# A change to a kernel

A Trainium2 kernel in raw Bass. Each change is traced through the code before it is run; then its result is given, and at the end why.

## The inputs

From the reference program:

~~~python
kernel_name = 'mk_xattn_ffn_d1_seqx_r8_b61e9e'
~~~

The reference program's inputs, by name, type and shape:

~~~text
x: float32 [64, 128, 128]
ctx_1024: float32 [64, 120, 128]
L0_xattn_wq: float32 [128, 128]
L0_xattn_bq: float32 [128]
L0_xattn_wk: float32 [128, 128]
L0_xattn_bk: float32 [128]
L0_xattn_wv: float32 [128, 128]
L0_xattn_bv: float32 [128]
L0_xattn_wo: float32 [128, 128]
L0_xattn_bo: float32 [128]
L0_ffn_gate_w: float32 [8, 128]
L0_ffn_expert_bias: float32 [8]
L0_ffn_w1: float32 [8, 128, 352]
L0_ffn_w2: float32 [8, 352, 128]
L0_ffn_w3: float32 [8, 128, 352]
~~~

## The kernel

This version passes the check below. Parts that the changes do not touch are left out, as marked.

~~~python
from collections import namedtuple
from contextlib import ExitStack
import concourse.bass as bass
from concourse import mybir
F32 = mybir.dt.float32
F32R = mybir.dt.float32r
BF16 = mybir.dt.bfloat16
I32 = mybir.dt.int32
U32 = mybir.dt.uint32
ALU = mybir.AluOpType
ACT = mybir.ActivationFunctionType
AX = mybir.AxisListType
P = 128
HEADS = 16
EPS = 1e-5
def due(n):
    return not isinstance(n, int) or n > 0
def at(step, i, count, first=0):
    if first <= i < count:
        step(i)
def build(nc, x, ctx_in, wqT, bq, wkT, bk, wvT, bv, woT, bo, gateT, ebias, w1, w2, w3, out):
    B, S, D = x.shape
    K = ctx_in.shape[1]
    DH = D // HEADS
    E, _, HID = w1.shape
    T = B * S
    SCALE = float(DH) ** -0.5
    QUADS, PAIRS, HALVES = B // 4, B // 2, 2 * B
    HC = (HID + P - 1) // P
    CHUNK = [min(P, HID - c * P) for c in range(HC)]
    EARLY = QUADS * 3 // 4
    PART = EARLY, QUADS - EARLY
    T_OF = [4 * S * n for n in PART]
    CAP = [n + P for n in T_OF]
    NT_OF = [2 * n // P + E - 1 for n in T_OF]
    NT, NT0 = sum(NT_OF), NT_OF[0]
    assert NT0 <= P
    SPARE = (E - 1) * P
    ROW = D + 1
    NOWHERE = 4 * T
    VW = 32
# ... lines 42 to 47 left out
    y_dram = [nc.dram_tensor(f"expert_results{i}", [2 * n, D], F32, kind="Internal").ap()
              for i, n in enumerate(T_OF)]
    table_dram = nc.dram_tensor("tile_table", [2, 2, P], I32, kind="Internal").ap()
    with ExitStack() as stack:
# ... lines 52 to 58 left out
        wq_s, wk_s, wv_s, wo_s = (sb(n, [P, D]) for n in ("wq_s", "wk_s", "wv_s", "wo_s"))
        gate_s = sb("gate_s", [P, E])
        bq_s, bk_s, bqs_s = sb("bq_s", [P, 1]), sb("bk_s", [P, 1]), sb("bqs_s", [P, 1])
        bv_s, bo_b, bo_sum, eb_b = sb("bv_s", [P, 1]), sb("bo_b", [P, D]), sb("bo_sum", [P, D]), sb("eb_b", [P, E])
        w1_h, w1_l = sb("w1_h", [P, E * HID], F32R), sb("w1_l", [P, E * HID], F32R)
        w3_h, w3_l = sb("w3_h", [P, E * HID], F32R), sb("w3_l", [P, E * HID], F32R)
        w2_s = sb("w2_s", [P, HC, E * D])
        w_in = sb("w_in", [P, 2, HID])
        ident = sb("ident", [P, P])
        before = sb("before", [P, P], BF16)
# ... lines 69 to 73 left out
        x_s, c_s = sb("x_s", [P, 3, 2 * D]), sb("c_s", [P, 3, 2 * D])
        x2 = sb("x2", [P, B, D])
# ... lines 76 to 79 left out
        xn, xcT = sb("xn", [P, 4, D]), sb("xcT", [P, 2 * P + 2 * K])
        wq_p, wk_p = sb("wq_p", [P, D]), sb("wk_p", [P, D])
# ... lines 82 to 88 left out
        rden, on, onT = sb("rden", [P, 16, 2]), sb("on", [P, 2, D]), sb("onT", [P, 2 * P])
        xn2, xn2T = sb("xn2", [P, 2, 4, D]), sb("xn2T", [P, 4 * P])
# ... lines 91 to 107 left out
        t_exp, t_row = sb("t_exp", [1, 8 + (NT + 3) // 4 * 4], I32), sb("t_row", [1, NT], I32)
        NX = 12
        old_q = qs[:, :, :, :, :, :].rearrange("p r s e b q -> p r (s e b q)").bitcast(F32)
        xs = old_q[:, 2, 0:NX * ROW].rearrange("p (q r) -> p q r", q=NX)
        xsT_h, xsT_l = (qk[:, n, 0:4 * P].rearrange("p (q t) -> p q t", q=4) for n in range(2))
        free = 0
        act = v1[:, free:free + 2 * HID].rearrange("p (h n) -> p h n", h=2)
        free += 2 * HID
        hid = v1[:, free:free + 2 * HID].rearrange("p (h n) -> p h n", h=2)
        free += 2 * HID
        hidT = v1[:, free:free + 2 * HC * P].rearrange("p (h c t) -> p h c t", h=2, c=HC)
        free += 2 * HC * P
        y_s = v1[:, free:free + 4 * D].rearrange("p (q d) -> p q d", q=4)
        LG, YB = 4, 4
# ... lines 122 to 131 stand in the diff
        spare_r, linked, spaced = sem("spare_r"), sem("linked"), sem("spaced")
        weights_h, weights_l = sem("weights_h"), sem("weights_l")
        piece_in = [sem(f"piece_in{n}") for n in range(2)]
        ATTENTION = ("stats1 var1 eps1 mean1 rstd1 shift1 xn xbo T T_e qk qh ql kh kl v v_e S max mT nm_e ST exp PV "
                     "U back rden on onT onT_e O x2 stats2 var2 eps2 mean2 rstd2 shift2 xn2 xn2T xn2T_e logits "
# ... lines 137 to 140 left out
        qk_out, nm_out, nm_in = sem("qk_out"), sem("nm_out"), sem("nm_in")
        stacked_q, stacked_k = sem("stacked_q"), sem("stacked_k")
        scat = [sem(f"scat{n}") for n in range(4)]
        table, ended, padded, pad_rows = sem("table"), sem("ended"), sem("padded"), sem("pad_rows")
        counted, table_out = sem("counted"), sem("table_out")
        EXPERTS = "xT xT_h xT_l h act hid hT hT_e y y_e".split()
        f = namedtuple("Experts", EXPERTS)(*[sem("f_" + n) for n in EXPERTS])
        tile_in = [sem(f"tile_in{n}") for n in range(NX)]
# ... lines 149 to 155 left out
        def piece(n):
            e = n // 2
            cols = slice(e * HID, e * HID + HID)
            return (w1, w1_h[:, cols], w1_l[:, cols], e) if n % 2 == 0 else (w3, w3_h[:, cols], w3_l[:, cols], e)
        def tile(step, t):
            if 0 <= t < NT:
                step(t, t % 4)
        def three_passes(eng, out, lhs, rhs, **where):
            (lh, ll), (rh, rl) = lhs, rhs
            eng.matmul(out, lh, rh, start=True, stop=False, **where)
            eng.matmul(out, lh, rl, start=False, stop=False, **where)
            return eng.matmul(out, ll, rh, start=False, stop=True, **where)
# ... lines 168 to 170 left out
        def _(eng):
            def load_x(p):
# ... lines 173 to 176 left out
            def load_c(p):
# ... lines 178 to 180 left out
            def write_rows(p):
# ... lines 182 to 187 left out
            def stack_q(p):
# ... lines 189 to 192 left out
                for t, cols in enumerate((QH, QL, QH)):
                    for e in range(2):
                        eng.dma_start(qs[4 * e + t:P:8, p % 3, :, e, :, :].rearrange("p s b q -> p s (b q)").bitcast(F32),
                                      parts[e, :, :, cols]).then_inc(stacked_q, 16)
            def stack_k(p):
# ... lines 198 to 201 left out
                for t, cols in enumerate((KH, KH, KL)):
                    eng.dma_start(ks[t:P:4, p % 3, :, :].bitcast(F32), parts[:, :, cols]).then_inc(stacked_k, 16)
            def write_maxima(p):
# ... lines 205 to 208 left out
            def stack_maxima(p):
# ... lines 210 to 213 left out
            def load_piece(n):
# ... lines 215 to 217 left out
            load_x(0)
            load_c(0)
# ... lines 220 to 231 left out
            def later(n):
                if 2 <= n < 2 + HC:
                    h = n - 2
                    eng.dma_start(
                        w2_s[0:CHUNK[h], h, :].rearrange("p (e n) -> p e n", e=E),
                        w2[:, h * P:h * P + CHUNK[h], :].rearrange("e p n -> p e n")).then_inc(ffn_weights, 16)
                if 5 <= n < 5 + E - 1:
                    if n == 5:
                        eng.wait_ge(pad_rows, 2)
# ... lines 241 to 263 stand in the diff
                eng.load(end_rows, ends[0:1, i, :])
                for reg in end_rows:
# ... lines 266 to 277 stand in the diff
            def tiles_ready(i):
                for u in range(4):
                    eng.wait_ge(scat[u], 32 * sum(PART[:i + 1]))
                eng.wait_ge(padded, 16 * E * (i + 1))
                eng.wait_ge(spare_r, 16 * 2 * (E - 1))
                eng.wait_ge(table, 32 * (i + 1))
            def tile_load(t, q):
                i = t >= NT0
                if t == 0: eng.wait_ge(c.ST, HALVES - 8)
                if due(t - NX + 1):
                    eng.wait_ge(f.xT, t - NX + 1)
                    eng.wait_ge(tile_out[q], ((t - NX) // 4 + 1) * 16)
                row = eng.value_load(t_row[0:1, t:t + 1], min_val=0, max_val=E * CAP[i] + SPARE - P)
                eng.dma_start(xs[:, t % NX, :], xs_dram[i][bass.ds(row, P), :]).then_inc(tile_in[t % NX], 16)
            def results_there(i):
                for q in range(4):
                    eng.wait_ge(tile_out[q], 16 * ((sum(NT_OF[:i + 1]) - q + 3) // 4))
            def y_load(n):
                q, i = n % YB, n >= EARLY
                if n < YB: eng.wait_ge(c.ST, HALVES)
                if due(n - YB + 1): eng.wait_ge(total, n - YB + 1)
# ... lines 299 to 310 stand in the diff
                    tiles_ready(1)
                tile(tile_load, t)
                n = t - NT0 - 10
                if n == 0:
# ... lines 315 to 318 left out
            for n in range(EARLY, QUADS):
                y_load(n)
        @block.gpsimd
        def _(eng):
            made = [0]
            def const(ins):
                ins.then_inc(consts, 1)
# ... lines 326 to 328 left out
            const(eng.memset(ident[:, :], 0.0))
            const(eng.affine_select(out=ident[:, :], in_=ident[:, :], compare_op=ALU.not_equal, fill=1.0,
# ... lines 331 to 352 left out
            eng.memset(padding[:, 0:D], 0.0).then_inc(pad_rows, 1)
            eng.memset(padding[:, D:ROW].bitcast(I32), NOWHERE).then_inc(pad_rows, 1)
# ... lines 355 to 376 left out
            def keep_input(p):
# ... lines 378 to 381 left out
                eng.tensor_tensor(x2[:, 2 * p:2 * p + 2, :], x_s[:, p % 3, :].rearrange("p (b d) -> p b d", b=2),
                                  bo_sum[:, :].unsqueeze(1).broadcast_to((P, 2, D)), ALU.add).then_inc(c.xbo, 1)
            def gated_row(b, k):
# ... lines 385 to 390 left out
                eng.tensor_tensor(rows[:, u, k, 0:D], xn2[:, n % 2, u, :],
                                  gates[:, n % 2, u, k:k + 1].broadcast_to((P, D)), ALU.mult).then_inc(c.rows, 1)
            def placed_row(b, k):
                eng.tensor_copy(rows[:, b % 4, k, D:ROW].bitcast(I32), place_of[:, b, k:k + 1]).then_inc(c.placed, 1)
# ... lines 395 to 429 left out
            def results(t, q):
                i = t >= NT0
                eng.wait_ge(f.y_e, t + 1)
                if t < NX: eng.wait_ge(tile_in[t], 16)
# ... lines 434 to 446 left out
            first, sends = 4 * (QUADS - 3), 2 * 4 * 3
# ... lines 448 to 460 left out
        def _(eng):
# ... lines 462 to 471 left out
            eng.tensor_tensor(bo_sum[:, :], bo_b[:, :], m_c[:, 0:D], ALU.add).then_inc(bo_ready, 1)
            def stats1(b):
# ... lines 474 to 477 left out
                eng.bn_stats(st1[:, b % 4, :], x_s[:, p % 3, u * D:u * D + D]).then_inc(c.stats1, 1)
# ... lines 479 to 504 left out
            def denominators(m):
                eng.wait_ge(c.back, m + 1)
                if due(m): eng.wait_ge(c.on, m)
                eng.reciprocal(rden[:, :, :], o_all[:, :, DH:2 * DH + 2:DH + 1]).then_inc(c.rden, 1)
            def divide(m):
                eng.wait_ge(c.rden, m + 1)
                if due(m): eng.wait_ge(c.onT, m)
                eng.tensor_tensor(on[:, :, :].rearrange("p b (t j d) -> p (b t) j d", j=2, d=DH),
                                  o_all[:, :, 0:2 * DH + 2].rearrange("p t (j e) -> p t j e", j=2)[:, :, :, 0:DH],
                                  rden[:, :, :].unsqueeze(3).broadcast_to((P, 16, 2, DH)), ALU.mult).then_inc(c.on, 1)
            def residual(m):
                eng.wait_ge(c.O, m + 1)
                eng.wait_ge(c.xbo, m + 1)
                two = x2[:, 2 * m:2 * m + 2, :].rearrange("p b d -> p (b d)")
                eng.tensor_tensor(two, m_c[:, 0:2 * D], two, ALU.add).then_inc(c.x2, 1)
            def stats2(b):
                eng.wait_ge(c.x2, b // 2 + 1)
                if due(b - 3): eng.wait_ge(c.var2, b - 3)
                settled(eng)
                eng.bn_stats(st2[:, b % 4, :], x2[:, b, :]).then_inc(c.stats2, 1)
# ... lines 525 to 533 left out
            def logit_max(n):
                eng.wait_ge(c.logits, n + 1)
# ... lines 536 to 581 left out
            def gate_sums(n):
                eng.wait_ge(c.gate_w, n + 1)
                if due(4 * n - 4): eng.wait_ge(c.rows, 8 * n - 8)
                eng.tensor_reduce(gates[:, n % 2, :, :], gate_w[:, :, :, :], AX.X, ALU.add).then_inc(c.gates, 1)
            def rank(n):
                h = n % 2
                eng.wait_ge(c.pos, n + 1)
                if due(n): eng.wait_ge(c.row_of, n)
                if due(n - 1): eng.wait_ge(c.place_w, n - 1)
                eng.tensor_tensor(
                    row_of[:, h, :, :], m_b[:, 4 * E:9 * E].rearrange("p (b e) -> p b e", e=E),
                    (second_row[:, :] if n == EARLY else row_of[:, 1 - h, 4, :]).unsqueeze(1).broadcast_to((P, 5, E)),
                    ALU.add).then_inc(c.row_of, 1)
            def place_parts(n):
                h = n % 2
                eng.wait_ge(c.row_of, n + 1)
                if due(n): eng.wait_ge(c.places, n)
                eng.tensor_tensor(place_w[:, :, :, :], chosen[:, h, 0:4, :, :],
                                  row_of[:, h, 0:4, :].unsqueeze(2).broadcast_to((P, 4, 2, E)),
                                  ALU.mult).then_inc(c.place_w, 1)
            def place_sums(n):
                eng.wait_ge(c.place_w, n + 1)
                for u in range(4):
                    if due(n - 1): eng.wait_ge(scat[u], 32 * (n - 1))
                with nc.allow_low_precision(reason="row numbers are whole and below 2**24"):
                    eng.tensor_reduce(places[:, n % 2, :, :], place_w[:, :, :, :], AX.X, ALU.add).then_inc(c.places, 1)
# ... lines 608 to 612 left out
            def link(ins):
                ins.then_inc(linked, 1)
# ... lines 615 to 629 left out
            def tile_rows(i):
                link(eng.tensor_tensor(passes[:, :], tvec[:, :].broadcast_to((P, E)), upto[:, :], ALU.is_ge))
                link(eng.tensor_tensor(skips[:, :], passes[:, :], jump[:, :], ALU.mult))
                sums(skip[:, :], skips[:, :])
                sums(passed[:, :], passes[:, :])
                eng.scalar_tensor_tensor(out=tile_col[:, i, 0:1], in0=tvec[:, :], scalar=float(P),
                                         in1=skip[:, :], op0=ALU.mult, op1=ALU.add).then_inc(counted, 1)
                eng.tensor_scalar(tile_col[:, i, 1:2], passed[:, :], float(E - 1), None, ALU.min).then_inc(counted, 1)
            link(eng.memset(t_exp[:, :], 0))
            for n in range(-6, QUADS - 1):
                at(var2, 4 * n - 4, B)
                at(logit_max, n - 2, QUADS)
                at(var2, 4 * n - 3, B)
                at(logit_shift, n - 2, QUADS)
                at(low_q, 2 * n + 4, PAIRS)
                at(maxima, 8 * n + 10, HALVES)
                at(ex_sum, n - 2, QUADS)
                at(low_k, 2 * n + 4, PAIRS)
                at(clear_queries, 2 * n + 5, 3)
                at(share, n - 2, QUADS)
                at(residual, 2 * n - 1, PAIRS)
                at(maxima, 8 * n + 11, HALVES)
                at(probabilities, n - 2, QUADS)
                at(var1, 4 * n + 14, B)
                at(stats2, 4 * n - 2, B)
                at(bias, n - 2, QUADS)
                at(denominators, 2 * n, PAIRS)
# ... lines 657 to 662 left out
                at(divide, 2 * n, PAIRS)
# ... lines 664 to 673 left out
                at(one_hot, n - 2, QUADS)
# ... lines 675 to 677 left out
                at(rank, n - 2, QUADS)
# ... lines 679 to 681 left out
                at(gate_parts, n - 2, QUADS)
                at(place_parts, n - 2, QUADS)
                at(gate_sums, n - 2, QUADS)
                at(var1, 4 * n + 16, B)
                at(place_sums, n - 2, QUADS)
                at(denominators, 2 * n + 1, PAIRS)
                at(var1, 4 * n + 17, B)
                at(stats1, 4 * n + 18, B)
                at(divide, 2 * n + 1, PAIRS)
                at(maxima, 8 * n + 16, HALVES)
                at(residual, 2 * n, PAIRS)
                at(low_part, n + 1, QUADS)
                at(stats2, 4 * n, B)
                at(stats2, 4 * n + 1, B)
# ... lines 696 to 702 stand in the diff
                if due(t - 1): eng.wait_ge(f.hT, t - 1)
                eng.tensor_tensor(hid[:, h, :], h3_b[h][:, 0:HID], act[:, h, :], ALU.mult).then_inc(f.hid, 1)
            def hidden(t, q):
                h = q % 2
                eng.wait_ge(f.hT, t + 1)
                if due(t - 1): eng.wait_ge(f.y, t - 1)
# ... lines 709 to 715 stand in the diff
            def add_up(n):
                q, whole = n % YB, x2[:, n * LG:n * LG + LG, :]
                eng.wait_ge(y_in[q], (n - q) * 4 + 16)
# ... lines 719 to 729 stand in the diff
                    stats2(B - 3)
                if r == 3:
                    stats2(B - 2)
                    stats2(B - 1)
# ... lines 734 to 736 left out
                for n, first in ((QUADS - 2, 6), (QUADS - 1, 26)):
                    if r == first:
                        logit_max(n)
                        logit_shift(n)
                    if r == first + 2:
                        ex_sum(n)
                        share(n)
                    if r == first + 3:
                        probabilities(n)
                        bias(n)
                    if r in (first + 4, first + 5):
                        b = 4 * n + 2 * (r - first - 4)
                        best(b)
                        best(b + 1)
                    if r in (first + 6, first + 7):
                        b = 4 * n + 2 * (r - first - 6)
                        best_index(b)
                        best_index(b + 1)
                    if r == first + 8:
                        one_hot(n)
                        gate_parts(n)
                    if r == first + 10:
                        rank(n)
                        place_parts(n)
                    if r == first + 11:
                        gate_sums(n)
                        place_sums(n)
                if r == 39: tile_counts(1)
                if r == 41: tile_rows(1)
            n, k = QUADS - 1, QUADS - 3
# ... lines 767 to 769 left out
            logit_shift(k)
            ex_sum(k)
            share(k)
            residual(2 * n - 1)
# ... lines 774 to 779 stand in the diff
            best(4 * k + 1)
            best_index(4 * k)
            best(4 * k + 2)
            divide(2 * n)
            var2(4 * n - 2)
            var2(4 * n - 1)
            best(4 * k + 3)
            best_index(4 * k + 1)
            best_index(4 * k + 2)
# ... lines 789 to 805 stand in the diff
            for n in range(EARLY, QUADS):
                add_up(n)
        @block.scalar
        def _(eng):
            eng.wait_ge(ready, N_READY)
            def normalise1(b):
# ... lines 812 to 814 left out
                eng.activation(xn[:, b % 4, :], x_s[:, p % 3, u * D:u * D + D], ACT.Identity,
                               bias=sh1[:, p % 2, u:u + 1], scale=rs1[:, p % 2, u:u + 1]).then_inc(c.xn, 1)
            def inputs(p):
                eng.wait_ge(c.T, p + 1)
                if due(p): eng.wait_ge(c.v, p)
                eng.activation(xcT[:, :], m_a[:, 0:2 * P + 2 * K], ACT.Copy).then_inc(c.T_e, 1)
            def high_q(p):
                eng.wait_ge(c.qk, p + 1)
                if due(p - 1): eng.wait_ge(qk_out, 16 * (p - 1))
                eng.activation(qk[:, p % 2, QH], m_a[:, 0:2 * P], ACT.Identity, bias=bqs_s[:, 0:1]).then_inc(c.qh, 1)
            def high_k(p):
                eng.wait_ge(c.qk, p + 1)
                if due(p - 1): eng.wait_ge(qk_out, 16 * (p - 1))
                eng.activation(qk[:, p % 2, KH], m_a[:, 2 * P:2 * P + 2 * K], ACT.Identity,
                               bias=bk_s[:, 0:1]).then_inc(c.kh, 1)
            def values(p):
# ... lines 831 to 834 left out
                eng.activation(
                    v1[0:K, p % 4 * part:p % 4 * part + part].rearrange("k (n w) -> k n w", w=VW)[:, :, 0:DH],
                    m_a[0:K, 0:2 * D].rearrange("k (n d) -> k n d", d=DH), ACT.Copy).then_inc(c.v_e, 1)
            def shifts(p):
                eng.wait_ge(c.mT, p + 1)
                if due(p - 1): eng.wait_ge(nm_out, 16 * (p - 1))
                eng.activation(nm_s[:, p % 2, :], m_c[0:2 * HEADS, 0:P], ACT.Copy).then_inc(c.nm_e, 1)
            def exps(g):
                eng.wait_ge(c.ST, g + 1)
                if due(g - 1): eng.wait_ge(c.PV, g - 1)
                eng.activation(pT[0:K, g % 2 * 1024:g % 2 * 1024 + 1024].rearrange("k (a t) -> k a t", a=2),
                               turned_b[0:K, :, :], ACT.Exp).then_inc(c.exp, 1)
            def context(m):
                eng.wait_ge(c.PV, 4 * m + 4)
                if due(m): eng.wait_ge(c.back, m)
                eng.activation(uT[:, :], u_b[:, :], ACT.Copy).then_inc(c.U, 1)
            def heads(m):
                eng.wait_ge(c.onT, m + 1)
                if due(m): eng.wait_ge(c.O, m)
                eng.activation(onT[:, :], m_c[:, 0:2 * P], ACT.Copy).then_inc(c.onT_e, 1)
            def normalise2(b):
# ... lines 856 to 859 left out
                eng.activation(xn2[:, h, u, :], x2[:, b, :], ACT.Identity, bias=sh2[:, h, u:u + 1],
                               scale=rs2[:, h, u:u + 1]).then_inc(c.xn2, 1)
            def normed(n):
                eng.wait_ge(c.xn2T, n + 1)
                if due(n): eng.wait_ge(c.logits, n)
# ... lines 865 to 872 left out
            for n in range(-6, QUADS - 2):
# ... lines 874 to 876 left out
                at(high_part, n + 2, QUADS)
                at(exps, 8 * n + 15, HALVES)
                at(inputs, 2 * n + 7, PAIRS)
                at(context, 2 * n + 3, PAIRS)
                at(heads, 2 * n + 2, PAIRS)
# ... lines 882 to 894 left out
                at(normed, n, QUADS)
                at(high_q, 2 * n + 8, PAIRS)
                at(high_k, 2 * n + 8, PAIRS)
                at(heads, 2 * n + 3, PAIRS)
                at(normalise1, 4 * n + 18, B)
                at(normalise1, 4 * n + 19, B)
                at(router, n, QUADS)
                at(exps, 8 * n + 20, HALVES)
                at(context, 2 * n + 4, PAIRS)
                at(exps, 8 * n + 21, HALVES)
# ... lines 905 to 911 stand in the diff
            def silu(t, q):
                h = q % 2
                eng.wait_ge(f.h, t + 1)
                if due(t - 1): eng.wait_ge(f.hid, t - 1)
                eng.activation(act[:, h, :], h1_b[h][:, 0:HID], ACT.Silu).then_inc(f.act, 1)
            def result(t, q):
                eng.wait_ge(f.y, t + 1)
                if due(t - q): eng.wait_ge(tile_out[q], (t - q) * 4)
                eng.activation(y_s[:, q, :], y_b[:, 0:D], ACT.Copy).then_inc(f.y_e, 1)
            def store(n):
                eng.wait_ge(total, n + 1)
# ... lines 923 to 938 stand in the diff
                    normalise2(4 * n + 1)
                if r == 2:
                    normalise2(4 * n + 2)
                    normalise2(4 * n + 3)
# ... lines 943 to 952 left out
                if r >= NT0 + 10 and (r - NT0 - 10) % 2 == 0:
                    at(store, (r - NT0 - 10) // 2, EARLY)
            for n in range(EARLY, QUADS):
                store(n)
            for q in range(YB):
                eng.wait_ge(stored[q], 16 * (QUADS // YB))
        @block.tensor
        def _(eng):
            eng.wait_ge(consts, N_CONSTS)
            eng.wait_ge(late_weights, 16 * N_LATE)
            eng.matmul(m_c[:, 0:D], bv_s[:, 0:1].broadcast_to((P, P)), wo_s[:, :],
                       start=True, stop=True).then_inc(bo_p, 1)
            eng.wait_ge(bo_ready, 1)
            def keep_clock_up(n, into=m_c):
                for _ in range(n):
                    eng.matmul(into[:, :], ones[:, :], ones[:, 0:1].broadcast_to((P, 512)), start=True, stop=True)
            def turn_inputs(p):
                eng.wait_ge(c_in[p % 3], 16 * (p // 3 + 1))
                eng.wait_ge(c.xn, 2 * p + 2)
                if due(p): eng.wait_ge(c.v_e, p)
                for u in range(2):
                    eng.transpose(m_a[:, u * P:u * P + P], xn[:, (2 * p + u) % 4, :], ident[:, :])
                for u in range(2):
                    ins = eng.transpose(m_a[:, 2 * P + u * K:2 * P + u * K + K], c_s[0:K, p % 3, u * D:u * D + D],
                                        ident[0:K, 0:K])
                ins.then_inc(c.T, 1)
            def project(p):
# ... lines 980 to 982 left out
                eng.matmul(m_a[:, 0:2 * P], wq_p[:, :], xcT[:, 0:2 * P], start=True, stop=True)
                eng.matmul(m_a[:, 2 * P:2 * P + 2 * K], wk_p[:, :], xcT[:, 2 * P:2 * P + 2 * K],
                           start=True, stop=True).then_inc(c.qk, 1)
            def values(p):
                eng.wait_ge(c.ql, p + 1)
                eng.wait_ge(c.kl, p + 1)
                for u in range(2):
                    ins = eng.matmul(m_a[0:K, u * D:u * D + D], xcT[:, 2 * P + u * K:2 * P + u * K + K], wv_s[:, :],
                                     start=True, stop=True)
                ins.then_inc(c.v, 1)
            def scores(g):
                p, u, h = g // 4, g // 2 % 2, g % 2
                if g % 4 == 0:
                    eng.wait_ge(stacked_q, STACK_Q * (p + 1))
                    eng.wait_ge(stacked_k, STACK_K * (p + 1))
                if due(g): eng.wait_ge(c.max, g)
                keep_clock_up(16 if g == 0 else 1, score_b[:, 0, :])
                for n in range(4):
                    s, e = 2 * h + n // 2, n % 2
                    for a in range(2):
                        rows_a = slice(64 * a, 64 * a + 63)
                        ins = eng.matmul(score_b[:, a, n * K:n * K + K], qs[rows_a, p % 3, s, e, u, :],
                                         ks[rows_a, p % 3, s, u * K:u * K + K],
                                         start=True, stop=True, tile_position=(64 * a, 0))
                ins.then_inc(c.S, 1)
            def turn_maxima(p):
                eng.wait_ge(c.max, 4 * p + 4)
                if p % 2 == 1:
                    if due(p - 2): eng.wait_ge(c.onT_e, p - 2)
                if due(p - 2 - p % 2): eng.wait_ge(c.x2, p - 2 - p % 2)
                eng.transpose(m_c[0:2 * HEADS, 0:P], nm[:, p % 2, :], ident[:, :]).then_inc(c.mT, 1)
            def turned_scores(g):
                p, u, h = g // 4, g // 2 % 2, g % 2
                if g % 4 == 0:
                    eng.wait_ge(nm_in, 16 * (p + 1))
                if due(g): eng.wait_ge(c.exp, g)
                for n in range(2):
                    s = 2 * h + n
                    for a in range(2):
                        rows_a = slice(64 * a, 64 * a + 64)
                        ins = eng.matmul(turned_b[0:K, a, n * 2 * P:n * 2 * P + 2 * P],
                                         ks[rows_a, p % 3, s, u * K:u * K + K], qs[rows_a, p % 3, s, :, u, :],
                                         start=True, stop=True, tile_position=(64 * a, 0))
                ins.then_inc(c.ST, 1)
            def mix(g):
                b, h = g // 2, g % 2
                eng.wait_ge(c.exp, g + 1)
                if g % 4 == 0:
                    eng.wait_ge(c.v_e, g // 4 + 1)
                    if due(g // 4): eng.wait_ge(c.U, g // 4)
                col = (b % 2 * 2 + h) * P
                for e in range(2):
                    for n in range(4):
                        s, a = n // 2, n % 2
                        w = (b % 8 * HEADS + 4 * (2 * h + s) + 2 * a + e) * VW - e * (DH + 1)
                        t = g % 2 * 1024 + a * 512 + (2 * s + e) * P
                        ins = eng.matmul(u_b[VW * n:VW * n + VW, col:col + P], v1[0:K, w:w + VW], pT[0:K, t:t + P],
                                         start=(e == 0), stop=(e == 1), tile_position=(0, VW * n))
                ins.then_inc(c.PV, 1)
            def turn_back(m):
                eng.wait_ge(c.U, m + 1)
                if due(m): eng.wait_ge(c.on, m)
                if m % 2 == 0:
                    if due(m // 2 - 1): eng.wait_ge(c.lsub, m // 2 - 1)
                else:
                    if due((m - 3) // 2): eng.wait_ge(c.row_of, (m - 3) // 2)
                for a in range(4):
                    ins = eng.transpose(m_b[:, a * P:a * P + P], uT[:, a * P:a * P + P], ident[:, :])
                ins.then_inc(c.back, 1)
            def turn_normed(n):
                eng.wait_ge(c.xn2, 4 * n + 4)
                eng.wait_ge(c.on, min(2 * n + 4, PAIRS))
                if due(n): eng.wait_ge(c.row_of, n)
                for u in range(4):
                    ins = eng.transpose(m_b[:, u * P:u * P + P], xn2[:, n % 2, u, :], ident[:, :])
                ins.then_inc(c.xn2T, 1)
            def logits(n):
                eng.wait_ge(c.xn2T_e, n + 1)
                for u in range(4):
                    ins = eng.matmul(m_b[:, u * E:u * E + E], xn2T[:, u * P:u * P + P], gate_s[:, :],
                                     start=True, stop=True)
                ins.then_inc(c.logits, 1)
            def ranks(n):
                eng.wait_ge(c.chosen, n + 1)
                eng.wait_ge(c.on, min(2 * n + 5, PAIRS))
                picked = chosen[:, n % 2, :, :, :]
                for k in range(2):
                    eng.matmul(m_b[:, 4 * E:9 * E], before[:, :], picked[:, :, k, :], start=(k == 0), stop=False)
                for b in range(4):
                    for k in range(2):
                        ins = eng.matmul(m_b[:, (5 + b) * E:9 * E], ones[:, :],
                                         picked[:, b:b + 1, k, :].broadcast_to((P, 4 - b, E)),
                                         start=False, stop=(b == 3 and k == 1))
                ins.then_inc(c.pos, 1)
            def turn_heads(m):
                eng.wait_ge(c.on, m + 1)
                eng.wait_ge(c.nm_e, min(m + 3, PAIRS))
                if due(m): eng.wait_ge(c.x2, m)
                for u in range(2):
                    ins = eng.transpose(m_c[:, u * P:u * P + P], on[:, u, :], ident[:, :])
                ins.then_inc(c.onT, 1)
            def out_proj(m):
                eng.wait_ge(c.onT_e, m + 1)
                eng.wait_ge(c.nm_e, min(m + 4 - m % 2, PAIRS))
                for u in range(2):
# ... lines 1088 to 1094 stand in the diff
                at(scores, 8 * n + 7, HALVES)
                at(turned_scores, 8 * n + 1, HALVES)
                at(mix, 8 * n, HALVES)
                at(values, 2 * n + 3, PAIRS)
                at(turn_back, 2 * n - 1, PAIRS)
                at(turn_maxima, 2 * n + 1, PAIRS)
                at(turned_scores, 8 * n + 2, HALVES)
                at(turn_inputs, 2 * n + 4, PAIRS)
                at(scores, 8 * n + 8, HALVES)
                at(turned_scores, 8 * n + 3, HALVES)
                at(out_proj, 2 * n - 2, PAIRS)
                at(mix, 8 * n + 1, HALVES)
                at(turn_normed, n - 2, QUADS)
                at(scores, 8 * n + 9, HALVES)
                at(project, 2 * n + 4, PAIRS)
                at(logits, n - 2, QUADS)
                at(turn_heads, 2 * n - 1, PAIRS)
                at(scores, 8 * n + 10, HALVES)
                at(mix, 8 * n + 2, HALVES)
                at(turned_scores, 8 * n + 4, HALVES)
                at(out_proj, 2 * n - 1, PAIRS)
                at(mix, 8 * n + 3, HALVES)
                at(scores, 8 * n + 11, HALVES)
                at(turned_scores, 8 * n + 5, HALVES)
                at(values, 2 * n + 4, PAIRS)
                at(mix, 8 * n + 4, HALVES)
                at(turn_back, 2 * n, PAIRS)
                at(turn_maxima, 2 * n + 2, PAIRS)
                at(turned_scores, 8 * n + 6, HALVES)
                at(mix, 8 * n + 5, HALVES)
                at(scores, 8 * n + 12, HALVES)
                at(turned_scores, 8 * n + 7, HALVES)
                at(turn_inputs, 2 * n + 5, PAIRS)
                at(mix, 8 * n + 6, HALVES)
                at(scores, 8 * n + 13, HALVES)
# ... lines 1130 to 1199 stand in the diff
    import concourse.bacc as bacc
    from concourse.bass_utils import run_bass_kernel_spmd
    p = "L0_xattn_"
    laid = {
        "x": inputs["x"], "ctx_in": inputs["ctx_1024"],
# ... lines 1205 to 1219 left out
~~~

## The check

Each version is built for the chip and then run in the instruction-level simulator with its race detector on. The run must end, and the outputs must be finite and agree with the reference within bounds. A version can fail by a data race, a semaphore race, a deadlock, NaN or inf, wrong values, a read of memory that it has not written, or a refusal by the build. The simulator fills memory that was never written with NaN and refuses most reads of bytes that still belong to an earlier tile.

## Change 1, to the kernel above

~~~diff
--- before.py
+++ after.py
@@ -122,10 +122,12 @@
         both = old_q[:, 0:2, :].rearrange("p r n -> p (r n)").rearrange("p (y g k d) -> p y g k d", y=YB, g=LG, k=2)
         score_b, turned_b = ps("score_b", [P, 2, 512]), ps("turned_b", [P, 2, 512])
         u_b, m_a, m_b, m_c = (ps(n, [P, 512]) for n in ("u_b", "m_a", "m_b", "m_c"))
-        h1_b, h3_b = (score_b[:, 0, :], score_b[:, 1, :]), (turned_b[:, 0, :], turned_b[:, 1, :])
+        h1_b, h3_b = (score_b[:, 0, :], turned_b[:, 0, :]), (score_b[:, 1, :], turned_b[:, 1, :])
         hT_b, y_b = m_a, u_b
         def xT_b(t):
-            return score_b[:, 1, t * P:t * P + P] if t < 2 else turned_b[:, 1, 0:P] if t == 2 else m_c[:, 0:P]
+            return m_a[:, t * P:t * P + P] if t < 2 else u_b[:, (t - 2) * P:(t - 1) * P] if t < 4 else m_c[:, 0:P]
+        def turned_in_round(r):
+            return {0: (), 1: (2, 3), 2: (), 3: (4,), 4: (5, 6)}.get(r, (r + 2,))
         weights, ffn_weights, consts = sem("weights"), sem("ffn_weights"), sem("consts")
         late_weights, cleared_q, cleared_v = sem("late_weights"), sem("cleared_q"), sem("cleared_v")
         ready, bo_p, bo_ready = (sem(n) for n in ("ready", "bo_p", "bo_ready"))
@@ -241,23 +243,6 @@
                     for i in range(2):
                         r = E * CAP[i] + (n - 5) * P
                         eng.dma_start(xs_dram[i][r:r + P, :], padding[:, :]).then_inc(spare_r, 16)
-            for n in range(-6, QUADS + 6):
-                at(write_rows, 2 * n + 6, PAIRS)
-                at(load_c, 2 * n + 9, PAIRS, 1)
-                at(load_x, 2 * n + 10, PAIRS, 1)
-                at(write_maxima, 2 * n + 4, PAIRS)
-                at(stack_k, 2 * n + 6, PAIRS)
-                at(stack_maxima, 2 * n + 4, PAIRS)
-                at(stack_q, 2 * n + 6, PAIRS)
-                at(load_x, 2 * n + 11, PAIRS, 1)
-                at(write_rows, 2 * n + 7, PAIRS)
-                at(load_c, 2 * n + 10, PAIRS, 1)
-                at(write_maxima, 2 * n + 5, PAIRS)
-                at(stack_k, 2 * n + 7, PAIRS)
-                at(stack_maxima, 2 * n + 5, PAIRS)
-                at(stack_q, 2 * n + 7, PAIRS)
-                at(load_piece, n + 3, QUADS)
-                later(n)
             end_rows = [eng.alloc_register(f"end_row{e}") for e in range(E)]
             def pad_ends(i):
                 eng.wait_ge(ended, i + 1)
@@ -266,12 +251,13 @@
                     row = bass.RuntimeValue.of_register_unchecked(reg).with_bounds(min_val=0, max_val=E * CAP[i] - P)
                     eng.dma_start(xs_dram[i][bass.ds(row, P), :], padding[:, :]).then_inc(padded, 16)
             def write_table(i):
-                n, first = NT_OF[i], NT0 * i
                 eng.wait_ge(counted, 2 * (i + 1))
                 eng.wait_ge(linked, 1)
                 for k in range(2):
                     eng.dma_start(table_dram[i, k].rearrange("(p a) -> p a", a=1), tile_col[:, i, k:k + 1]
                                   ).then_inc(table_out, 16)
+            def read_table(i):
+                n, first = NT_OF[i], NT0 * i
                 eng.wait_ge(table_out, 32 * (i + 1))
                 for k, dst in enumerate((t_row[0:1, first:first + n], t_exp[0:1, 4 + first:4 + first + n])):
                     eng.dma_start(dst, table_dram[i, k:k + 1, 0:n]).then_inc(table, 16)
@@ -299,12 +285,33 @@
                 first = (n - EARLY * i) * LG
                 src = y_dram[i].rearrange("(p b k) d -> p b k d", p=P, k=2)[:, first:first + LG, :, :]
                 eng.dma_start(both[:, q, :, :, :], src).then_inc(y_in[q], 16)
-            pad_ends(0)
-            write_table(0)
+            for n in range(-6, QUADS - 2):
+                at(write_rows, 2 * n + 6, PAIRS)
+                at(load_c, 2 * n + 9, PAIRS, 1)
+                at(load_x, 2 * n + 10, PAIRS, 1)
+                at(write_maxima, 2 * n + 4, PAIRS)
+                at(stack_k, 2 * n + 6, PAIRS)
+                at(stack_maxima, 2 * n + 4, PAIRS)
+                at(stack_q, 2 * n + 6, PAIRS)
+                at(load_x, 2 * n + 11, PAIRS, 1)
+                at(write_rows, 2 * n + 7, PAIRS)
+                at(load_c, 2 * n + 10, PAIRS, 1)
+                if n == QUADS - 3:
+                    write_table(0)
+                    pad_ends(0)
+                    read_table(0)
+                at(write_maxima, 2 * n + 5, PAIRS)
+                at(stack_k, 2 * n + 7, PAIRS)
+                at(stack_maxima, 2 * n + 5, PAIRS)
+                at(stack_q, 2 * n + 7, PAIRS)
+                at(load_piece, n + 3, QUADS)
+                later(n)
             tiles_ready(0)
             for t in range(NT):
                 if t == NT0 - 30:
                     write_table(1)
+                if t == NT0 - 26:
+                    read_table(1)
                 if t == NT0 - 20:
                     pad_ends(1)
                 if t == NT0:
@@ -696,7 +703,7 @@
                 at(maxima, 8 * n + 17, HALVES)
                 if n == EARLY + 1:
                     tile_counts(0)
-            tile_rows(0)
+                    tile_rows(0)
             def gated(t, q):
                 h = q % 2
                 eng.wait_ge(f.act, t + 1)
@@ -709,7 +716,7 @@
                 eng.tensor_copy(hidT[:, h, :, :],
                                 hT_b[:, 0:HC * P].rearrange("p (c t) -> p c t", c=HC)).then_inc(f.hT_e, 1)
             def tokens_low(t, q):
-                eng.wait_ge(f.xT_h, max(t + 1, 2))
+                eng.wait_ge(f.xT_h, t + 1 + (t < 4 and t % 2 == 0))
                 if t == 0: eng.wait_ge(qk_out, 16 * PAIRS)
                 if due(t - 3): eng.wait_ge(f.h, t - 3)
                 eng.tensor_tensor(xsT_l[:, q, :], xT_b(t), xsT_h[:, q, :], ALU.subtract).then_inc(f.xT_l, 1)
@@ -719,11 +726,6 @@
                 eng.tensor_tensor(whole, whole, both[:, q, :, 0, :], ALU.add).then_inc(added, 1)
                 eng.wait_ge(added, n + 1)
                 eng.tensor_tensor(whole, whole, both[:, q, :, 1, :], ALU.add).then_inc(total, 1)
-            def place(n):
-                rank(n)
-                place_parts(n)
-                gate_sums(n)
-                place_sums(n)
             def last_quads(r):
                 if r == 2:
                     stats2(B - 4)
@@ -774,6 +776,8 @@
             probabilities(k)
             stats2(4 * n - 2)
             bias(k)
+            tile(tokens_low, 0)
+            tile(tokens_low, 1)
             denominators(2 * n)
             best(4 * k)
             stats2(4 * n - 1)
@@ -789,17 +793,23 @@
             best_index(4 * k + 3)
             one_hot(k)
             gate_parts(k)
-            tile(tokens_low, 0)
-            tile(tokens_low, 1)
-            place(k)
-            denominators(2 * n + 1)
-            divide(2 * n + 1)
-            residual(2 * n)
             for r in range(NT + 2):
-                if r == 1: residual(PAIRS - 1)
                 tile(gated, r)
-                tile(tokens_low, r + 2)
-                tile(hidden, r - 1)
+                if r == 1:
+                    residual(2 * n)
+                    tile(hidden, 0)
+                    rank(k)
+                if r == 3: residual(2 * n + 1)
+                for t in turned_in_round(r):
+                    tile(tokens_low, t)
+                if r == 1:
+                    denominators(2 * n + 1)
+                    divide(2 * n + 1)
+                    place_parts(k)
+                    gate_sums(k)
+                    place_sums(k)
+                else:
+                    tile(hidden, r - 1)
                 last_quads(r)
                 if r >= NT0 + 9 and (r - NT0 - 9) % 2 == 0:
                     at(add_up, (r - NT0 - 9) // 2, EARLY)
@@ -905,7 +915,7 @@
                 at(values, 2 * n + 8, PAIRS)
                 at(shifts, 2 * n + 6, PAIRS)
             def tokens_high(t, q):
-                eng.wait_ge(f.xT, max(t + 1, 2))
+                eng.wait_ge(f.xT, t + 1 + (t < 4 and t % 2 == 0))
                 if t == 0: eng.wait_ge(qk_out, 16 * PAIRS)
                 if due(t - 3): eng.wait_ge(f.h, t - 3)
                 eng.activation(xsT_h[:, q, :], xT_b(t), ACT.Copy).then_inc(f.xT_h, 1)
@@ -923,16 +933,17 @@
                 dst = out.rearrange("b s d -> s b d")[:, n * LG:n * LG + LG, :]
                 eng.dma_start(dst, x2[:, n * LG:n * LG + LG, :]).then_inc(stored[n % YB], 16)
             n, m = QUADS - 2, QUADS - 1
+            tile(tokens_high, 0)
+            tile(tokens_high, 1)
             exps(HALVES - 2)
             exps(HALVES - 1)
             heads(PAIRS - 2)
-            context(PAIRS - 1)
-            tile(tokens_high, 0)
-            tile(tokens_high, 1)
             for r in range(NT + 2):
                 tile(silu, r)
-                if r == 0: heads(PAIRS - 1)
-                tile(tokens_high, r + 2)
+                if r == 0: context(PAIRS - 1)
+                if r == 2: heads(PAIRS - 1)
+                for t in turned_in_round(r):
+                    tile(tokens_high, t)
                 tile(result, r - 2)
                 if r == 1:
                     normalise2(4 * n)
@@ -1088,7 +1099,57 @@
                     ins = eng.matmul(m_c[:, u * D:u * D + D], onT[:, u * P:u * P + P], wo_s[:, :],
                                      start=True, stop=True)
                 ins.then_inc(c.O, 1)
-            for n in range(-6, QUADS):
+            near = [eng.alloc_register(f"expert{n}") for n in range(8)]
+            def expert(t, group):
+                return eng.snap(near[t - group + 4], min_val=0, max_val=E - 1)
+            def experts(group):
+                if group < NT0 <= group + 4:
+                    eng.wait_ge(table, 64)
+                eng.load(near, t_exp[0:1, group:group + 8])
+            def tokens(t, q):
+                eng.wait_ge(tile_in[t % NX], 16 * (t // NX + 1))
+                if t == 0: eng.wait_ge(c.v_e, PAIRS)
+                if t == 2: eng.wait_ge(c.U, PAIRS)
+                if t == 4: eng.wait_ge(c.x2, PAIRS)
+                if t > 4: eng.wait_ge(f.xT_l, t)
+                eng.transpose(xT_b(t), xs[:, t % NX, 0:D], ident[:, :]).then_inc(f.xT, 1)
+            def up(t, q):
+                h = q % 2
+                if t == 0: eng.wait_ge(c.max, HALVES)
+                if t == 1: eng.wait_ge(c.exp, HALVES)
+                eng.wait_ge(f.xT_l, t + 1)
+                if due(t - 1): eng.wait_ge(f.hid, t - 1)
+                e = expert(t, t - q)
+                tok = xsT_h[:, q, :], xsT_l[:, q, :]
+                cols = bass.ds(e * HID, HID)
+                three_passes(eng, h1_b[h][:, 0:HID], tok, (w1_h[:, cols], w1_l[:, cols]))
+                three_passes(eng, h3_b[h][:, 0:HID], tok, (w3_h[:, cols], w3_l[:, cols])).then_inc(f.h, 1)
+            def turn_hidden(t, q):
+                h = q % 2
+                eng.wait_ge(f.hid, t + 1)
+                if t == 0: eng.wait_ge(f.xT_l, 2)
+                if due(t): eng.wait_ge(f.hT_e, t)
+                for k in range(HC):
+                    ins = eng.transpose(hT_b[0:CHUNK[k], k * P:k * P + P],
+                                        hid[:, h, k * P:k * P + CHUNK[k]], ident[:, :])
+                ins.then_inc(f.hT, 1)
+            def down(t, q):
+                h = q % 2
+                eng.wait_ge(f.hT_e, t + 1)
+                if t == 0: eng.wait_ge(f.xT_l, 4)
+                if due(t): eng.wait_ge(f.y_e, t)
+                e = expert(t, t - t % 4 if q == 0 else t - t % 4 + 4)
+                for k in range(HC):
+                    ins = eng.matmul(y_b[:, 0:D], hidT[0:CHUNK[k], h, k, :],
+                                     w2_s[0:CHUNK[k], k, bass.ds(e * D, D)],
+                                     start=(k == 0), stop=(k == HC - 1))
+                ins.then_inc(f.y, 1)
+            def last_quads(r):
+                for n, first in ((QUADS - 2, 3), (QUADS - 1, 23)):
+                    if r == first: turn_normed(n)
+                    if r == first + 2: logits(n)
+                    if r == first + 12: ranks(n)
+            for n in range(-6, QUADS - 1):
                 at(scores, 8 * n + 6, HALVES)
                 at(turned_scores, 8 * n, HALVES)
                 at(ranks, n - 3, QUADS)
@@ -1130,70 +1191,61 @@
                 at(turn_heads, 2 * n, PAIRS)
                 at(mix, 8 * n + 7, HALVES)
                 at(project, 2 * n + 5, PAIRS)
+            n, g, m = QUADS - 1, HALVES - 8, PAIRS - 2
+            scores(g + 6)
+            turned_scores(g)
+            ranks(n - 3)
+            scores(g + 7)
+            turned_scores(g + 1)
+            mix(g)
+            turn_back(m - 1)
+            turn_maxima(m + 1)
+            turned_scores(g + 2)
+            turned_scores(g + 3)
+            out_proj(m - 2)
+            mix(g + 1)
+            turn_normed(n - 2)
+            logits(n - 2)
+            turn_heads(m - 1)
+            mix(g + 2)
+            turned_scores(g + 4)
+            out_proj(m - 1)
+            mix(g + 3)
+            turned_scores(g + 5)
+            mix(g + 4)
             eng.wait_ge(table, 32)
+            experts(0)
+            tile(tokens, 0)
+            tile(tokens, 1)
+            turn_back(m)
+            turned_scores(g + 6)
+            mix(g + 5)
             eng.wait_ge(ffn_weights, 16 * HC)
             eng.wait_ge(weights_l, PIECES)
-            near = [eng.alloc_register(f"expert{n}") for n in range(8)]
-            def expert(t, group):
-                return eng.snap(near[t - group + 4], min_val=0, max_val=E - 1)
-            def experts(group):
-                if group < NT0 <= group + 4:
-                    eng.wait_ge(table, 64)
-                eng.load(near, t_exp[0:1, group:group + 8])
-            def tokens(t, q):
-                eng.wait_ge(tile_in[t % NX], 16 * (t // NX + 1))
-                if t == 0: eng.wait_ge(c.max, HALVES)
-                if t == 2: eng.wait_ge(c.exp, HALVES)
-                if t == 3: eng.wait_ge(c.x2, PAIRS)
-                if t >= 4: eng.wait_ge(f.xT_l, t)
-                eng.transpose(xT_b(t), xs[:, t % NX, 0:D], ident[:, :]).then_inc(f.xT, 1)
-            def up(t, q):
-                h = q % 2
-                eng.wait_ge(f.xT_l, 3 if t == 1 else t + 1)
-                if due(t - 1): eng.wait_ge(f.hid, t - 1)
-                e = expert(t, t - q)
-                tok = xsT_h[:, q, :], xsT_l[:, q, :]
-                cols = bass.ds(e * HID, HID)
-                three_passes(eng, h1_b[h][:, 0:HID], tok, (w1_h[:, cols], w1_l[:, cols]))
-                three_passes(eng, h3_b[h][:, 0:HID], tok, (w3_h[:, cols], w3_l[:, cols])).then_inc(f.h, 1)
-            def turn_hidden(t, q):
-                h = q % 2
-                eng.wait_ge(f.hid, t + 1)
-                if due(t): eng.wait_ge(f.hT_e, t)
-                for k in range(HC):
-                    ins = eng.transpose(hT_b[0:CHUNK[k], k * P:k * P + P],
-                                        hid[:, h, k * P:k * P + CHUNK[k]], ident[:, :])
-                ins.then_inc(f.hT, 1)
-            def down(t, q):
-                h = q % 2
-                eng.wait_ge(f.hT_e, t + 1)
-                if due(t): eng.wait_ge(f.y_e, t)
-                e = expert(t, t - t % 4 if q == 0 else t - t % 4 + 4)
-                for k in range(HC):
-                    ins = eng.matmul(y_b[:, 0:D], hidT[0:CHUNK[k], h, k, :],
-                                     w2_s[0:CHUNK[k], k, bass.ds(e * D, D)],
-                                     start=(k == 0), stop=(k == HC - 1))
-                ins.then_inc(f.y, 1)
-            def last_quads(r):
-                for n, first in ((QUADS - 2, 3), (QUADS - 1, 23)):
-                    if r == first: turn_normed(n)
-                    if r == first + 2: logits(n)
-                    if r == first + 12: ranks(n)
-            tile(tokens, 0)
-            tile(tokens, 1)
-            ranks(QUADS - 3)
-            turn_back(PAIRS - 1)
-            out_proj(PAIRS - 2)
-            experts(0)
-            for r in range(NT + 2):
+            tile(up, 0)
+            turned_scores(g + 7)
+            mix(g + 6)
+            turn_heads(m)
+            mix(g + 7)
+            for r in range(1, NT + 2):
                 tile(up, r)
                 if r % 4 == 3 and r + 1 < NT + 2:
                     experts(r + 1)
-                if r == 0: turn_heads(PAIRS - 1)
-                if r == 1: out_proj(PAIRS - 1)
-                tile(tokens, r + 2)
+                if r == 1:
+                    out_proj(m)
+                    ranks(n - 2)
+                    tile(turn_hidden, 0)
+                if r == 2: turn_heads(m + 1)
+                if r == 3: out_proj(m + 1)
+                now = turned_in_round(r)
+                if r != 3: tile(tokens, now[0] if now else NT)
+                if r == 1:
+                    tile(tokens, now[1])
+                    turn_back(m + 1)
                 tile(down, r - 2)
-                tile(turn_hidden, r - 1)
+                if r > 1: tile(turn_hidden, r - 1)
+                if r == 3: tile(tokens, now[0])
+                if r == 4: tile(tokens, now[1])
                 last_quads(r)
 def kernel(**inputs):
     import numpy as np
~~~

### Trace

1. The diff, hunk by hunk.
   - h1_b/h3_b: tile parity 0 takes both score_b banks, parity 1 both turned_b banks. xT_b moves to m_a (tiles 0, 1), u_b (2, 3), m_c (4 on). `turned_in_round` is new.
   - SP: the attention loop ends at QUADS-3. write_table(0), pad_ends(0) and read_table(0) run in its last trip; write_table is split; read_table(1) runs at NT0-26.
   - DVE: tile_rows(0) moves into the loop. tokens_low(0), (1) come before denominators. Round 1 takes residual, hidden(0), rank, tokens_low(2), (3), denominators, divide and the places.
   - ACT: tokens_high(0), (1) precede the last exps; context moves to round 0 and heads to round 2.
   - PE: the last attention trip is written out, with tokens(0), (1) and up(0) inside it.

2. Sizes. load_piece runs to QUADS and piece(n) uses e = n//2, so QUADS appears to be 2E. The late rounds 39/41 against NT0-30 fit QUADS=16, E=8, B=64, PAIRS=32, HALVES=128, EARLY=12, NT0=96+7=103. These are used below.

3. Does the shorter SP loop drop work? Last n is 13. write_rows(31), stack_q(31) and stack_k(31) fall at n=12, write_maxima(31) and stack_maxima(31) at n=13, load_piece(15) at n=12. later(n) needs n up to 11. Nothing is lost.

4. Can write_table(0) block attention? It waits `counted >= 2`, from tile_rows(0) at the end of DVE n=13. SP reaches it after write_maxima(30), whose maxima go through turn_maxima(30), waiting `c.max >= 124`. maxima(123) is in DVE n=14, after tile_rows(0). DVE n=13 needs at most scores(121), stacked by SP at n=12, and PE trip 14 work needing nm_in 30, stacked at n=12. So no cycle. read_table(0) needs only its own DMAs; pad_ends(0) needs `ended` from tile_counts(0), just before tile_rows(0). The body of tile_counts is left out, but its place is unchanged. Padding rows were filled before n=5.

5. Are tiles available for tokens(0)? tiles_ready(0) wants scat for 12 quads. place_sums(11) is in DVE n=13, and the gpsimd tail begins with quad 13 (`first = 4 * (QUADS - 3)`), so quad 11 is sent in its main loop. tile_load(0) waits `c.ST >= 120`, leaving pairs 30 and 31 in slots 0 and 1; xs lies in slot 2. PE has passed turned_scores(119) by then, so this wait cannot depend on tokens.

6. Bank m_a. tokens(0) waits `c.v_e >= 32`; values on PE waited for ql and kl, so no reader remains. tokens(0) and (1) write columns 0:256 of one bank. Could ACT read while tokens(1) writes? tokens_high(0) waits 0+1+1=2, so no. tokens_low(0) waits xT_h >= 2, so ACT has left too. turn_hidden(0) waits xT_l >= 2. Later turn_hidden waits hT_e.

7. Bank u_b. tokens(2) waits `c.U >= 32`; tokens(3) follows on PE, whose matmuls complete in order (the Trainium skill, TensorE page). tokens_high(2) waits xT >= 4, tokens_low(2) xT_h >= 4, down(0) xT_l >= 4. Later down calls wait y_e. Each handover covers the whole bank.

8. Bank m_c. tokens(4) waits x2 >= 32, the last reader of out_proj(31). tokens(5) waits xT_l >= 5, tokens(6) xT_l >= 6. The missing wait for t=4 itself concerns u_b and is not needed.

9. Score and turned banks. up(0) waits c.max 128, and scores(127) was issued earlier. up(1) waits c.exp 128. up(2) waits hid >= 1. Silu(0) reads score bank 0 only after f.h, incremented by the last h3 matmul, so up(0) is finished with both banks. PSUM collisions are by bank × quadrant (the Trainium skill, PSUM page); up(1) is in other banks.

10. m_b. turn_back(30) waits lsub >= 14, from logit_shift(13), which DVE does before tokens_low(0). ranks(13) waits on >= 31, from divide(30). turn_back(31) is odd and waits row_of >= (31-3)//2 = 14, from rank(13). turn_normed(14) waits on >= 32 and row_of >= 14. The new order of rank before denominators(31) matches PE.

11. Alias in v1: silu(0) and gated(0) may now run while mix(g+7) reads v1; mix(g+6) precedes turn_heads(30) on PE, and heads(30) waits for that before silu(0). It reads b=63, b%8=7, columns above 3584. act[0] and hid[0] end at 3*HID, at most 1536 since HID fits one bank. mix(g+5) and earlier precede up(0) on PE. hidT follows turn_hidden(0) and y_s follows down(0), after all mixes. Disjoint. xsT_h/xsT_l over qk wait `qk_out >= 512`, and tile 4 waits f.h >= 1.

12. Progress before round 1. PE: tokens 0, 1, turn_back(30), turned_scores(126) (exp 126, from exps(125) in ACT's loop at 8*13+21), mix(125), up(0), turned_scores(127), mix(126), turn_heads(30), mix(127). ACT: high 0, 1, exps 126, 127, heads(30), silu(0), context(31). DVE: low 0, 1, then denominators(30), divide(30). up(0) needs only low 0; turn_back(30) needs U 31, from context(30), at 2*13+4. All advance.

13. Round 1. PE: up(1), out_proj(30), ranks(13), turn_hidden(0), tokens 2, 3, turn_back(31). DVE: gated(1), residual(30), hidden(0), rank(13), low 2, 3, denominators(31), divide(31), places. ACT: silu(1), high 2, 3. Each DVE wait has its PE producer in PE's list, in the same order but for ranks(13) and turn_hidden(0), which wait for neither hidden(0) nor rank(13); gated(0) precedes turn_hidden(0).

14. Rounds 2 to 4. Round 2: turn_heads(31) needs on 32 and x2 31; heads(31) follows silu(2), result(0) follows down(0). Round 3: out_proj(31) precedes down(1), turn_hidden(2), tokens(4); DVE does residual(31), low 4, hidden(2). Round 4: tokens(6) follows turn_hidden(3), which needs hid 4 and hT_e 3, both from DVE round 3; down(2) needs y_e 2 from ACT round 3. low 6 therefore gets its tile. stats2(60) at r=2 needs x2 31, stats2(62) at r=3 needs x2 32, both set.

15. Middle and end. Round 50 turns tile 52; f.h >= 49 frees slot 0. In the last rounds tile() drops indices at NT, and round 2 passes NT deliberately. experts(4) at r=3 precedes down(1), which indexes near[1]; down(0) indexes near[4] of group 0. At SP t=73 write_table(1) wants DVE round 41, needing tiles up to 43 only; read_table(1) at 77 is before PE's wait of 64 for groups near 103. The gate rows of quad 13 are made in round 1 and used in a left-out gpsimd tail; y-tile slots need tile_out only from tile 4 on, and tile reloads from 12, so slack is wide.

16. Weighing. No fault is met on the printed lines. The riskiest new access is tokens(0) to tokens(3) sharing m_a and u_b with their readers and with hT_b/y_b; `t + 1 + (t < 4 and t % 2 == 0)` with the xT_l 2 and 4 waits closes it. The silu write beside the last mix is closed by columns. Remaining doubt lies in the left-out gpsimd tail. The forecast is a pass.

Verdict before the run: it passes the check (chance of passing: 86 in 100).

### Result

The version passed the check. It also gave the right result on a Trainium2 chip.

## Why change 1 passed

A near version failed with a data race:

~~~text
PsumBankConflict: PSUM bank conflict (core 0): DVE READ(m_a) and the earlier Activation READ(m_a) both use PSUM bank 5, partitions 0-31, and nothing orders them: the earlier instruction is Activation instruction #513 and engine DVE is only synchronized with Activation instructions through #512.
Prior Instruction I-12459 : ACT Activation wait:S[f_xT]>=2 out=[dt.float32r@qk_set+128:[[1984, 128], [1, 128]]] in=[dt.float32@m_a_set+128:[[512, 128], [1, 128]], 0, 1, 0] func=ActivationFunctionType.Copy  update:S[f_xT_h]++1
[cut]
~~~

From that version to this one:

~~~diff
--- before.py
+++ after.py
@@ -717,5 +717,5 @@
                                 hT_b[:, 0:HC * P].rearrange("p (c t) -> p c t", c=HC)).then_inc(f.hT_e, 1)
             def tokens_low(t, q):
-                eng.wait_ge(f.xT_h, t + 1)
+                eng.wait_ge(f.xT_h, t + 1 + (t < 4 and t % 2 == 0))
                 if t == 0: eng.wait_ge(qk_out, 16 * PAIRS)
                 if due(t - 3): eng.wait_ge(f.h, t - 3)
~~~

The weakest place is the shared bank of `xT_b(0)` and `xT_b(1)`, two column ranges of `m_a`. ScalarE reads each range in `tokens_high`, and VectorE reads it again in `tokens_low`. By the Trainium skill's PSUM page, two engines in one bank × quadrant collide even when both read and even at disjoint columns.

`eng.wait_ge(f.xT_h, t + 1 + (t < 4 and t % 2 == 0))` gives 2 for t = 0 and 4 for t = 2. VectorE therefore starts only after ScalarE has read both tiles of the bank. The same term on `f.xT` keeps ScalarE out until PE has written both. `turn_hidden(0)` and `down(0)` wait for `f.xT_l` 2 and 4 before PE reuses `m_a` and `u_b`.

The near version waited `t + 1`, that is 1 at t = 0. Its message names bank 5, ScalarE reading `m_a` at offset 128 (tile 1) with `update:S[f_xT_h]++1`, and VectorE synchronised only through #512, one instruction earlier. The unnamed VectorE read is likely `tokens_low(0)`. For t = 2 in `u_b` the same gap would follow; not run. The kernel before the change held tiles 0 and 1 together in one `score_b` bank and used `max(t + 1, 2)`.

The trace in hindsight. The forecast was right. Step 6 decided it: both engines' waits at t = 0 come to 2, and step 7 does the same for `u_b` with 4.

Step 4 says PE work "needing nm_in 30". In trip 14 the calls up to `scores(121)` include `turned_scores(112)` to `turned_scores(115)`, all pair 28, and the only `nm_in` wait among them, in `turned_scores(112)`, is for 29 stacked pairs; the conclusion stands. Step 12 says "up(0) needs only low 0", but it also waits for `c.max` 128, `ffn_weights` and `weights_l`.

Steps 4, 5 and 15 leaned on left-out `tile_counts` and gpsimd lines, and step 2 inferred its sizes. The pass settles the doubt about the gpsimd tail for this run.

To carry over. When two tiles are moved into one PSUM bank and quadrant and each is read by two engines, check that the second engine's first wait counts the first engine's reads of every tile there, not only of its own tile, unless another wait orders the first engine's later reads after the second engine's, as the wait of `tokens(5)` for `f.xT_l` 5 does in `m_c`.
